# A change to a kernel

A Trainium2 kernel in raw Bass. Each change is traced through the code before it is run; then its result is given, and at the end why.

## The inputs

From the reference program:

~~~python
kernel_name = 'mk_decoder_postln_d1_seqx_r4_838ca9'
~~~

The reference program's inputs, by name, type and shape:

~~~text
x: float32 [2, 512, 1024]
ctx_4096: float32 [2, 1024, 1024]
L0_attn_in_proj_w: float32 [1024, 4096]
L0_attn_conv_w: float32 [2048, 4]
L0_attn_conv_b: float32 [2048]
L0_attn_x_proj_w: float32 [96, 2048]
L0_attn_dt_proj_w: float32 [2048, 64]
L0_attn_dt_bias: float32 [2048]
L0_attn_A_log: float32 [2048, 16]
L0_attn_D_param: float32 [2048]
L0_attn_out_proj_w: float32 [1024, 2048]
L0_attn_dt_ln_w: float32 [64]
L0_attn_B_ln_w: float32 [16]
L0_attn_C_ln_w: float32 [16]
L0_xattn_Wq: float32 [1536, 1024]
L0_xattn_Wk: float32 [384, 1024]
L0_xattn_Wv: float32 [384, 1024]
L0_xattn_Wo: float32 [1024, 1536]
L0_ffn_w1: float32 [3584, 1024]
L0_ffn_w1_scale: float32 [28, 8]
L0_ffn_w3: float32 [3584, 1024]
L0_ffn_w3_scale: float32 [28, 8]
L0_ffn_w2: float32 [1024, 3584]
L0_ffn_w2_scale: float32 [8, 28]
~~~

## The kernel

This version passes the check below. Parts that the changes do not touch are left out, as marked.

~~~python
from collections import namedtuple
from collections import namedtuple
from contextlib import ExitStack
import numpy as np
import concourse.bass as bass
from concourse import mybir
F32 = mybir.dt.float32
F32R = mybir.dt.float32r
ALU = mybir.AluOpType
ACT = mybir.ActivationFunctionType
AX_X = mybir.AxisListType.X
P = 128
B, L, H = 2, 512, 1024
TOK = B * L
HT = H // P
DIN, NS, R, KC = 2048, 16, 64, 4
IT = DIN // P
# ... lines 18 to 20 left out
NH, KV, HD = 16, 4, 96
G = NH // KV
S = CTX + L
# ... lines 24 to 29 left out
TOP = 229344
LINE = 512
# ... lines 32 to 36 left out
    def sem(self, name):
        self.sems.append(self.nc.alloc_semaphore(name))
        return self.sems[-1]
# ... lines 40 to 50 left out
class Arena:
    def __init__(self, nc, phase, at=BASE):
        self.nc, self.phase, self.at = nc, phase, at
    def __call__(self, name, shape, dt=F32):
# ... lines 55 to 58 left out
        assert self.at + size <= TOP, (self.phase, name, self.at + size - TOP)
        t = self.nc.alloc_sbuf_tensor_at(f"{self.phase}_{name}", list(shape), dt, offset=self.at)
        self.at += size
        return t
    def align(self):
        self.at += (BASE - self.at) % LINE
        return self
def f32(ap):
    return ap.bitcast(F32)
# ... lines 68 to 72 left out
Scan = namedtuple("Scan", "sync scalar vector gpsimd tensor load_parameters load_rows load_dt load_u load_xs product early")
class OutputSteps:
    AHEAD, ROUNDED = 2, 1
    def __init__(self, nc, res, d):
        def sem(n):
# ... lines 78 to 85 stand in the diff
        self.rest = last
        low = Arena(nc, "step", TOP - 4 * B * IT * L)
        self.wraw = [low("wraw0", [P, HT, KV * HD])]
        self.w_hi = [w_hi0, low("w_hi1", [P, H], F32R)]
        assert low.at <= TOP - 4 * B * IT * L + 4 * 4 * 2 * L
        self.wraw.append(last("wraw1", [P, HT, KV * HD]))
# ... lines 92 to 95 left out
        self.hi_done, self.lo_done, self.used = sem("hi_done"), sem("lo_done"), sem("used")
# ... lines 97 to 111 left out
    def round(self, act, n):
        s = n % 2
        if n >= 2:
            act.wait_ge(self.used, n - 1)
        act.wait_ge(self.w_ld[s], 16 * (n // 2 + 1))
        self.nc.scalar.activation(self.w_hi[s][:], self.w[s][:], ACT.Copy).then_inc(self.hi_done, 1)
        act.wait_ge(self.gated, n + 1)
        self.nc.scalar.activation(self.a_hi[s][:], self.a[s][:], ACT.Copy).then_inc(self.hi_done, 1)
    def remainders(self, dve, n):
# ... lines 121 to 124 left out
        self.nc.vector.tensor_tensor(self.a_lo[s][:], self.a[s][:], f32(self.a_hi[s][:]), ALU.subtract).then_inc(self.lo_done, 1)
class FirstLoads:
    FROM, KT, KH = 112 * 1024, NH * HD // P, NH * HD // P // 2
    HEAD = B * NH - 6
    def __init__(self, nc, res):
        at = Arena(nc, "first", BASE + self.FROM)
        self.wo = at("wo", [P, self.KH, P])
        at = Arena(nc, "first", BASE + self.FROM + 4 * 2 * TOK)
        self.a = at("a", [P, self.KT, L])
        assert at.at <= BASE + self.FROM + 4 * HT * TOK
        at = Arena(nc, "first", BASE + self.FROM - 4 * self.KH * P)
# ... lines 136 to 141 left out
def mamba_in(nc, res, d, ps_all, scan):
    sb = Arena(nc, "in")
    def sem(n):
        return res.sem("in_" + n)
    NT = 2 * IT - ZN
    ND = 4
    xc = nc.alloc_sbuf_tensor_at("xc", [P, B * IT, L], F32, offset=TOP - 4 * B * IT * L)
# ... lines 149 to 175 left out
    assert sb.at <= TOP - 4 * B * IT * L
# ... lines 177 to 202 left out
    def sync(sp):
# ... lines 204 to 212 left out
        for s in range(2):
            sp.dma_start(w[s][:], d["w_in"][s]).then_inc(w_ld[s], 16)
            for k in range(4 * s, 4 * s + 4):
                sp.dma_start(x[:, k], d["x_t"][k]).then_inc(x_ld[k], 16)
# ... lines 217 to 251 left out
    def scalar(act):
        def split_w(s, load):
            act.wait_ge(w_ld[s], load)
            nc.scalar.activation(w_hi[s][:], w[s][:], ACT.Copy).then_inc(w_hi_done, 1)
        def next_w(m, s):
            act.wait_ge(main_done, m)
            split_w(1 - s, 16 * (m // 2 + 1 + s))
        def gate(m, s):
            act.wait_ge(main_done, m + 1)
            nc.scalar.activation(xz[s][:, :, KC - 1:], ps[s], ACT.Copy).then_inc(left, 1)
        act.sem_inc(left, 1)
        split_w(0, 16)
        for k in range(HT):
            act.wait_ge(x_ld[k], 16)
            nc.scalar.activation(x_hi[:, k], x[:, k], ACT.Copy).then_inc(x_hi_done, 1)
        act.wait_ge(init_done, 3)
        with act.Fori(0, IT // 2) as j:
            for s in range(2):
# ... lines 270 to 273 left out
                nc.scalar.activation(xz[s][:, :, KC - 1:], ps[s], ACT.Copy).then_inc(left, 1)
# ... lines 275 to 279 left out
                nc.scalar.activation(xc_hi[s][:], xc4[:, :, m, :], ACT.Copy).then_inc(xc_hi_done, 1)
        next_w(IT, 0)
        act.wait_ge(xproj_done, XP_LAST)
        nc.scalar.activation(ssm, ps_xp, ACT.Copy).then_inc(ssm_done, 1)
# ... lines 284 to 314 left out
    def vector(dve):
        def split_w(s, n):
            dve.wait_ge(w_hi_done, n)
            nc.vector.tensor_tensor(w_lo[s][:], w[s][:], f32(w_hi[s][:]), ALU.subtract).then_inc(w_lo_done, 1)
# ... lines 319 to 326 left out
        split_w(0, 1)
# ... lines 328 to 331 left out
        with dve.Fori(0, IT // 2) as j:
            for s in range(2):
                m = 2 * j + s
                dve.wait_ge(main_done, m)
                split_w(1 - s, m + 2)
# ... lines 337 to 341 left out
                nc.vector.tensor_scalar(acc[s][:], xz[s][:, :, 0:L], cw[:, m, 0:1], cb[:, bass.ds(m, 1)],
                                        ALU.mult, ALU.add).then_inc(conv_step, 1)
                for t in range(1, KC):
                    a, o = (acc, pre) if t % 2 else (pre, acc)
                    dve.wait_ge(conv_step, 4 * m + t)
                    nc.vector.scalar_tensor_tensor(o[s][:], xz[s][:, :, t:t + L], cw[:, m, t:t + 1], a[s][:],
                                                   ALU.mult, ALU.add).then_inc(conv_step, 1)
# ... lines 349 to 352 left out
        split_w(1, NT)
# ... lines 354 to 361 left out
        for i in range(IT):
            dve.wait_ge(e_done, i + 1)
            dve.wait_ge(dt_done, i)
            nc.vector.tensor_scalar(ps_t, ee[i % ND][:], 1.0, -1.0, ALU.add, ALU.add).then_inc(t_done, 1)
# ... lines 366 to 369 left out
            nc.vector.scalar_tensor_tensor(dd[i % ND][:], ps_x[i % 3], 0.0, ll[i % ND][:],
                                           ALU.max, ALU.add).then_inc(r_done, 1)
# ... lines 372 to 375 left out
            nc.vector.tensor_tensor(dd[i % ND][:], dd[i % ND][:], ps_t, ALU.add).then_inc(dt_done, 1)
# ... lines 377 to 393 left out
    def tensor(pe):
        def main(m, s, between=None, at=0):
            pe.wait_ge(w_lo_done, m + 1)
            pe.wait_ge(left, m)
            for k in range(HT):
# ... lines 399 to 401 left out
                for b in range(B):
                    c = slice(b * L, (b + 1) * L)
# ... lines 404 to 442 left out
def mamba_scan(nc, res, d, ps_all, steps):
    def sem(n):
        return res.sem("scan_" + n)
# ... lines 446 to 453 left out
    KW = KV * HD
# ... lines 455 to 481 left out
    late = TOP - 4 * B * IT * L
# ... lines 483 to 502 left out
    last = Arena(nc, "scan", late)
# ... lines 504 to 569 left out
    def product(pool, n):
        it, k = divmod(n, NK)
# ... lines 572 to 581 left out
    def sync(sp, before, free_early):
# ... lines 583 to 585 left out
        def load_gated(g):
            c = slice(GN * g, GN * (g + 1))
# ... lines 588 to 590 left out
        sp.dma_start(wk[:], d["w_k"]).then_inc(wk_ld, 16)
        load_chunk(sp, 0)
        sp.dma_start(wv[:], d["w_v"]).then_inc(wv_ld, 16)
        load_chunk(sp, 1)
        for it in range(NIT):
            if it:
                store(it - 1)
            if it == 1:
                for k in range(HT):
                    sp.dma_start(x[:, k], d["x_t"][k]).then_inc(x_ld, 16)
# ... lines 601 to 625 left out
            if it == NIT - 4:
                sp.wait_ge(z_mm, NZ)
                for n in range(steps.AHEAD):
                    steps.load(sp, n)
# ... lines 630 to 635 left out
    def scalar(act, before):
        def diagonal(it):
            nc.scalar.activation(d_diag[it % 2][:], ident[:], ACT.Copy, scale=d_p[:, it % IT:it % IT + 1]).then_inc(diag_done, 1)
        def store_keys(q):
            c, i = divmod(q, KF)
            b, at = divmod(c * TOKS, CTX)
            act.wait_ge(k_mm, q + 1)
            act.wait_ge(k_st[q % 2], 16 * (q // 2))
            nc.scalar.activation(kb[q % 2][:], ps_x[:, 0:TOKS], ACT.Copy).then_inc(kb_done, 1)
            act.wait_ge(kb_done, q + 1)
            act.dma_start(d["k"][b, i * P:(i + 1) * P, at:at + TOKS], kb[q % 2][:]).then_inc(k_st[q % 2], 16)
        def store_values(q):
            b, at = divmod(q, CTX // P)
            act.wait_ge(v_mm, q + 1)
            act.wait_ge(v_st[q % 2], 16 * (q // 2))
            nc.scalar.activation(vb[q % 2][:], ps_x[:, 0:KW], ACT.Copy).then_inc(vb_done, 1)
# ... lines 652 to 654 left out
        def store_z(i, of):
            act.wait_ge(z_st[i % 2], 16 * (i // 2))
            nc.scalar.activation(zb[i % 2][:], ps_x, ACT.Copy).then_inc(zb_done, 1)
            act.wait_ge(zb_done, i + 1)
            act.dma_start(of, zb[i % 2][:]).then_inc(z_st[i % 2], 16)
        def copy_gate(q):
            b, m = divmod(q, ZN)
# ... lines 662 to 680 left out
        def after(it):
            act.wait_ge(summed, CG * NB * (it + 1))
            act.wait_ge(y_st[it % 2], 16 * (it // 2))
            nc.scalar.activation(yb[it % 2][:], ps_y, ACT.Copy).then_inc(epi_done, 1)
# ... lines 685 to 693 left out
        nc.scalar.activation(a_neg[:], a_exp[:], ACT.Copy, scale=-1.0).then_inc(a_done, 1)
        act.wait_ge(a_done, 1)
        diagonal(0)
        for n in range(NP):
            it, k = divmod(n, NK)
# ... lines 699 to 706 left out
            group, step = divmod(n - GATE_FIRST, GATE_EVERY)
# ... lines 708 to 724 left out
            nc.scalar.activation(at[:, L:L + 1], ident[:, 0:1], ACT.Copy, scale=0.0).then_inc(a_ready, 1)
        for n in range(steps.AHEAD):
            steps.silu(act, n)
# ... lines 728 to 730 left out
        for n in range(steps.ROUNDED):
            steps.round(act, n)
        after(NIT - 1)
    def vector(dve):
# ... lines 735 to 742 left out
        for n in range(NP):
# ... lines 744 to 748 left out
            nc.vector.tensor_tensor_scan(out[:], ps_a[n % SA], dbx[n % SL][:], 0.0, ALU.mult, ALU.add).then_inc(scanned, 1)
# ... lines 750 to 754 left out
        for n in range(steps.ROUNDED):
            steps.remainders(dve, n)
    def gpsimd(pool):
# ... lines 758 to 768 left out
        for n in range(NP):
# ... lines 770 to 773 left out
            group, step = divmod(n - GATE_FIRST, GATE_EVERY)
            if 0 <= group < IT // GN and 0 < step - GATE_EVERY // 2 <= GN:
                gate(GN * group + step - GATE_EVERY // 2 - 1)
        for n in range(steps.AHEAD):
            steps.product(pool, n)
    def tensor(pe, before):
# ... lines 780 to 792 left out
        def key_unit(q, ks):
            c, i = divmod(q, KF)
# ... lines 795 to 800 left out
        def value_unit(q, ks):
            c, i = divmod(q, CV)
# ... lines 803 to 822 left out
        for t in range(NSUM):
            it, m = divmod(t, NB)
            if m == 0:
# ... lines 826 to 829 left out
                for c in range(CG):
                    strip = slice(c * CW, (c + 1) * CW)
# ... lines 832 to 847 left out
def mamba(nc, res, d, steps):
    ps_all = res.bank("mamba_ps", [P, 8, L])[:]
    scan = mamba_scan(nc, res, d, ps_all, steps)
    early = Phase(nc)
    first = mamba_in(nc, early, d, ps_all, scan)
    with nc.Block() as block:
        @block.sync
        def _(sp):
# ... lines 856 to 858 left out
        def _(act):
# ... lines 860 to 862 left out
        def _(dve):
# ... lines 864 to 866 left out
        def _(pool):
# ... lines 868 to 870 left out
        def _(pe):
            first.tensor(pe)
            scan.tensor(pe, first)
class Norm:
    def __init__(self, nc, res, phase, v, mean_w, eps, sq, std, rstd, ps_mean, ps_var, summed=False, shared=0, like=None, squares_of=None):
        def sem(n):
            return res.sem(f"{phase}_ln_{n}")
# ... lines 878 to 885 left out
        self.const_set = like.const_set if like else sem("const_set")
# ... lines 887 to 893 left out
    def constants(self):
        self.nc.vector.memset(self.mean_w[:], 1.0 / H).then_inc(self.const_set, 1)
        self.nc.vector.memset(self.eps[:, 0:1], LN_EPS).then_inc(self.const_set, 1)
# ... lines 897 to 899 left out
    def add(self, dve, m):
        dve.wait_ge(self.set, 2)
        dve.wait_ge(self.total_done, m)
        self.nc.vector.tensor_tensor(self.total[:], self.total[:], self.tile(m), ALU.add).then_inc(self.total_done, 1)
    def mean(self, pe):
        pe.wait_ge(self.const_set, 2)
        pe.wait_ge(self.total_done, HT)
        for b in range(self.parts):
            last = self.nc.tensor.matmul(self.ps_mean[:, b], self.mean_w[:], self.total[:, b], start=True, stop=True)
        last.then_inc(self.mean_done, 1)
# ... lines 910 to 919 left out
    def add_square(self, dve, m):
# ... lines 921 to 923 left out
        self.nc.vector.tensor_tensor(self.sq_total[:], self.sq_total[:], self.sq[m % 2][:], ALU.add).then_inc(self.sq_used, 1)
    def add_pairs(self, dve):
        for i in range(2):
            m = HT // 2 + 2 * i
            dve.wait_ge(self.sq_done, m + 2)
            self.nc.vector.tensor_tensor(self.sq_of[m][:], self.sq_of[m][:], self.sq_of[m + 1][:], ALU.add).then_inc(self.pair_done, 1)
# ... lines 930 to 951 left out
    def table(self, act):
        act.wait_ge(self.const_set, 2)
        self.nc.scalar.activation(self.eps[:, 1:2], self.eps[:, 0:1], ACT.Sqrt).then_inc(self.const_set, 1)
    def squares(self, act, tiles):
        for m in tiles:
# ... lines 957 to 999 left out
def project_norm_qkv(nc, res, d, ps, heads, steps):
    sb = Arena(nc, "mid")
    def sem(n):
        return res.sem("mid_" + n)
    KT = IT
    NSTEP = KT
    KW = KV * HD
# ... lines 1007 to 1010 left out
    wk_hi, wk_lo, wv_hi, wv_lo = (sb(n, [P, HT, KW], F32R) for n in ("wk_hi", "wk_lo", "wv_hi", "wv_lo"))
    kb = [sb(f"kb{s}", [P, L]) for s in range(KF)]
    vb = [sb(f"vb{s}", [P, KW]) for s in range(2)]
    qb = [sb(f"qb{s}", [P, B, L]) for s in range(2)]
# ... lines 1015 to 1021 left out
    sq = [sb(f"sq{s}", [P, L]) for s in range(2)]
    std = [sb(f"std{b}", [P, L]) for b in range(B)]
    rstd = [sb(f"rstd{b}", [P, L]) for b in range(B)]
    std_col = [sb(f"std_col{b}", [P, VT]) for b in range(B)]
# ... lines 1026 to 1037 stand in the diff
    q_st = [sem(f"q_st{s}") for s in range(2)]
    tile_done, v_done = sem("tile_done"), sem("v_done")
    kv_hi_done, kv_lo_done = sem("kv_hi_done"), sem("kv_lo_done")
    const_set, table_set = sem("const_set"), sem("table_set")
    total_done = [sem(f"total_done{b}") for b in range(B)]
# ... lines 1043 to 1048 left out
    var_done, var_col_done = sem("var_done"), sem("var_col_done")
    std_done, std_col_done = sem("std_done"), sem("std_col_done")
    rstd_done, rstd_col_done = sem("rstd_done"), sem("rstd_col_done")
    x1_done = sem("x1_done")
    k_mm, v_mm, kb_done, vb_done = sem("k_mm"), sem("v_mm"), sem("kb_done"), sem("vb_done")
# ... lines 1054 to 1059 stand in the diff
        def store_keys(b):
            for i in range(KF):
                sp.wait_ge(kb_done, KF * b + i + 1)
                sp.dma_start(d["k"][b, i * P:(i + 1) * P, CTX:CTX + L], kb[i][:]).then_inc(k_st, 16)
        def store_x1(b):
            for m in range(HT):
                sp.wait_ge(x1_done, HT * b + m + 1)
                sp.dma_start(d["x1"][m, :, b * L:(b + 1) * L], one(b, m)).then_inc(x1_st, 16)
        def load_wq(m):
            sp.dma_start(wq[m % 2][:], d["w_q"][m]).then_inc(wq_ld[m % 2], 16)
# ... lines 1070 to 1082 stand in the diff
        store_x1(0)
# ... lines 1084 to 1094 stand in the diff
                    sp.wait_ge(v_st[s], 16 * B * VT // 2)
                    sp.wait_ge(q_st[s], 16)
                heads.load_first(sp)
        sp.wait_ge(x1_st, 16 * B * HT)
# ... lines 1099 to 1109 stand in the diff
            nc.scalar.activation(sq[m % 2][:] if m else sq_total[b][:], one(b, m), ACT.Square).then_inc(sq_done[b], 1)
        def roots(b):
            act.wait_ge(var_col_done, b + 1)
            nc.scalar.activation(std_col[b][:], ps_c[:, VT * b:VT * (b + 1)], ACT.Sqrt, bias=eps[:, 0:1]).then_inc(std_col_done, 1)
            act.wait_ge(var_done, b + 1)
            nc.scalar.activation(std[b][:], ps_m[:, b], ACT.Sqrt, bias=eps[:, 0:1]).then_inc(std_done, 1)
        def values(b, i):
# ... lines 1117 to 1121 left out
            nc.scalar.activation(vb[n % 2][:], ps_v[:, n % 2, 0:KW], ACT.Copy, scale=rstd_col[b][:, i:i + 1]).then_inc(vb_done, 1)
# ... lines 1123 to 1125 left out
        def split_wq(m):
            act.wait_ge(wq_ld[m % 2], 16 * (m // 2) + 16)
            act.wait_ge(v_done, HT)
            if m >= 2:
                act.wait_ge(q_mm, B * (m - 1))
            nc.scalar.activation(wq_hi[m % 2][:], wq[m % 2][:], ACT.Copy).then_inc(wq_hi_done, 1)
        for n in range(NSTEP):
            if n >= steps.AHEAD:
# ... lines 1134 to 1141 stand in the diff
            split_and_square(0, m)
        roots(0)
        for m in range(HT):
            split_and_square(1, m)
# ... lines 1146 to 1152 left out
            values(1, i)
        for m in range(2, QF):
            split_wq(m)
            if m == 5:
# ... lines 1157 to 1172 stand in the diff
            dve.wait_ge(v_done, HT * b + m + 1)
            if m > 1:
                dve.wait_ge(total_done[b], m - 1)
            nc.vector.tensor_tensor(total[b][:], total[b][:] if m > 1 else one(b, 0), one(b, m), ALU.add).then_inc(total_done[b], 1)
        def center(b):
            dve.wait_ge(mean_done[b], 1)
# ... lines 1179 to 1184 stand in the diff
                                            ALU.subtract).then_inc(h_lo_done[b], 1)
        def reciprocals(b):
            dve.wait_ge(std_col_done, b + 1)
            nc.vector.reciprocal(rstd_col[b][:], std_col[b][:]).then_inc(rstd_col_done, 1)
# ... lines 1189 to 1200 left out
        def query(m):
            if m >= 2:
                dve.wait_ge(q_st[m % 2], 16 * (m // 2))
            for b in range(B):
                dve.wait_ge(q_mm, B * m + b + 1)
                nc.vector.tensor_tensor(qb[m % 2][:, b], rstd[b][:], ps_q[:, m % 2, b], ALU.mult).then_inc(qb_done, 1)
        nc.vector.memset(mean_w[:], 1.0 / H).then_inc(const_set, 1)
        nc.vector.memset(eps[:, 0:1], LN_EPS).then_inc(const_set, 1)
# ... lines 1209 to 1222 stand in the diff
        keys(0)
        center(1)
        for m in range(2):
            split_wq(m)
# ... lines 1227 to 1242 left out
    def gpsimd(pool):
        def add_squares(b):
            for m in range(1, HT):
# ... lines 1246 to 1248 left out
                nc.gpsimd.tensor_tensor(sq_total[b][:], sq_total[b][:], sq[m % 2][:], ALU.add).then_inc(sq_used[b], 1)
# ... lines 1250 to 1255 left out
        for n in range(steps.AHEAD, NSTEP):
            steps.product(pool, n)
# ... lines 1258 to 1262 left out
    def tensor(pe):
        def step(n):
            s, k = n % 2, n
            pe.wait_ge(steps.lo_done, 2 * n + 2)
            for m in range(HT):
                c = slice(m * P, (m + 1) * P)
# ... lines 1269 to 1274 stand in the diff
            pe.wait_ge(total_done[b], HT - 1)
            nc.tensor.matmul(ps_m[:, b], mean_w[:], total[b][:], start=True, stop=True).then_inc(mean_done[b], 1)
# ... lines 1277 to 1282 stand in the diff
            last.then_inc(var_col_done, 1)
            nc.tensor.matmul(ps_m[:, b], mean_w[:], sq_total[b][:], start=True, stop=True).then_inc(var_done, 1)
        def keys(b, at, between):
            if b:
                pe.wait_ge(kb_done, KF * b)
            for k in range(HT):
# ... lines 1289 to 1291 left out
                for i in range(KF):
                    c = slice(i * P, (i + 1) * P)
                    last = three_passes(nc, ps_k[:, i], wk_hi[:, k, c], wk_lo[:, k, c], h_hi[b][:, k], h_lo[b][:, k],
# ... lines 1295 to 1297 left out
        def values(b):
            for i in range(VT):
# ... lines 1300 to 1302 left out
                c = slice(i * P, (i + 1) * P)
                for k in range(HT):
                    last = three_passes(nc, ps_v[:, n % 2, 0:KW], h_hi[b][:, k, c], h_lo[b][:, k, c],
                                        wv_hi[:, k], wv_lo[:, k], k == 0, k == HT - 1)
                last.then_inc(v_mm, 1)
        def query(m):
            pe.wait_ge(wq_lo_done, m + 1)
            if m >= 2:
                pe.wait_ge(qb_done, B * (m - 1))
            for b in range(B):
                for k in range(HT):
                    last = three_passes(nc, ps_q[:, m % 2, b], wq_hi[m % 2][:, k], wq_lo[m % 2][:, k],
                                        h_hi[b][:, k], h_lo[b][:, k], k == 0, k == HT - 1)
                last.then_inc(q_mm, 1)
        def mean_and_variance():
            mean(1)
# ... lines 1319 to 1329 stand in the diff
        values(1)
        for b in range(B):
            pe.wait_ge(std_done, b + 1)
            pe.wait_ge(std_col_done, b + 1)
        pe.wait_ge(kb_done, B * KF)
# ... lines 1335 to 1342 left out
    def banks_free(pe, t):
        if t == 0:
            pe.wait_ge(qb_done, B * (QF - 1))
        if t == 4:
            pe.wait_ge(qb_done, B * QF)
    return Queries(sync, scalar, vector, gpsimd, tensor, banks_free)
def attention(nc, res, d, ps, attn, ahead):
    def sem(n):
        return res.sem("at_" + n)
# ... lines 1352 to 1367 left out
    k_hi, k_lo, v_hi, v_lo = zip(*((m(f"k_hi{s}", [P, S], F32R), m(f"k_lo{s}", [P, S], F32R),
                                    m(f"v_hi{s}", [P, ST, P], F32R), m(f"v_lo{s}", [P, ST, P], F32R))
                                   for s, m in enumerate((early, low))))
    q_hi, q_lo = zip(*((m(f"q_hi{s}", [P, L], F32R), m(f"q_lo{s}", [P, L], F32R))
# ... lines 1372 to 1374 left out
    late = Arena(nc, "at", TOP - 4 * 4 * HT * L + 1024).align()
# ... lines 1376 to 1385 left out
    id_ld, id_done, k_ld, v_ld = sem("id_ld"), sem("id_done"), sem("k_ld"), sem("v_ld")
# ... lines 1387 to 1397 left out
    def load_kv(sp, w):
        sp.dma_start(k[:], d["k"].rearrange("b (g e) s -> (b g) e s", g=KV)[w]).then_inc(k_ld, 16)
        sp.dma_start(v[:], d["v"].rearrange("b g p t d -> (b g) p t d")[w]).then_inc(v_ld, 16)
# ... lines 1401 to 1425 left out
    def sync(sp, free_early):
        load_q(sp, 2)
        for hd in range(NHD):
            w, g = divmod(hd, G)
# ... lines 1430 to 1443 left out
    def split_kv(act, w, part):
        s = w % 2
        if part < 3:
            c = slice(part * L, (part + 1) * L)
            act.wait_ge(k_ld, 16 * (w + 1))
            nc.scalar.activation(k_hi[s][0:HD, c], k[:, c], ACT.Copy).then_inc(k_hi_done, 1)
        else:
            c = slice((part - 3) * ST // 3, (part - 2) * ST // 3)
            act.wait_ge(v_ld, 16 * (w + 1))
            nc.scalar.activation(v_hi[s][:, c, 0:HD], v[:, c], ACT.Copy).then_inc(v_hi_done, 1)
    def round_queries(act, hd):
        act.wait_ge(q_ld[hd % 2], 16 * (hd // 2 + 1))
        nc.scalar.activation(q_hi[hd % NQ][0:HD], q[hd % 2][:], ACT.Copy).then_inc(q_hi_done, 1)
    def row(act, hd):
# ... lines 1458 to 1460 left out
        nc.scalar.activation(q_lo[hd % NQ][HD:HD + 1], ps_t[HD:HD + 1], ACT.Copy).then_inc(row_done, 1)
    def round_first(act):
# ... lines 1463 to 1469 left out
        nc.scalar.activation(ident_r[:], ident[:], ACT.Copy).then_inc(id_done, 1)
        round_queries(act, 1)
    def scalar(act):
        for hd in range(NHD):
            w, g = divmod(hd, G)
            for t in range(ST):
# ... lines 1476 to 1483 left out
                nc.scalar.activation(p_hi[t % NSL][:], p[t % NSL][:], ACT.Copy).then_inc(p_hi_done, 1)
                if t == 6 and hd + 2 < NHD:
                    round_queries(act, hd + 2)
                if (g, t) in SPLIT_AT and w + 1 < NW:
                    if (w, g, t) == (0, *SPLIT_AT[0]):
                        act.wait_ge(pool_set, POOL_SET)
                    split_kv(act, w + 1, SPLIT_AT.index((g, t)))
# ... lines 1491 to 1542 left out
    def vector(dve):
        for hd in range(NHD):
            w, g = divmod(hd, G)
# ... lines 1546 to 1600 left out
    def tensor(pe, banks_free):
        def scores(hd, t):
# ... lines 1603 to 1606 left out
            c = slice(t * P, (t + 1) * P)
# ... lines 1608 to 1610 left out
        def values(n):
            hd, t = divmod(n, ST)
# ... lines 1613 to 1620 left out
        for hd in range(NHD):
            w, g = divmod(hd, G)
# ... lines 1623 to 1626 left out
            for t in range(ST):
# ... lines 1628 to 1632 left out
                if t in MAX_AT and hd + 1 < NHD:
                    maximum(pe, hd + 1, MAX_AT.index(t))
# ... lines 1635 to 1641 left out
def heads_and_feed_forward(nc, res, d, steps, carried, attn, out, ahead):
# ... lines 1643 to 1645 left out
    first = project_norm_qkv(nc, early, d, ps, heads, steps)
    with nc.Block() as block:
        @block.sync
        def _(sp):
# ... lines 1650 to 1655 left out
        def _(act):
# ... lines 1657 to 1660 left out
        def _(dve):
# ... lines 1662 to 1665 left out
        def _(pool):
# ... lines 1667 to 1670 left out
        def _(pe):
# ... lines 1672 to 1674 left out
def attention_out_feed_forward(nc, res, d, ps, heads, attn, out, ahead):
    KT = NH * HD // P
    KH = KT // 2
    NLB = 2 * HT
    HK = HT // 2
# ... lines 1680 to 1682 left out
    sb = Arena(nc, "ff")
    def sem(n):
        return res.sem("ff_" + n)
    attn_at = Arena(nc, "ff_attn", sb.at)
    a_hi, a_lo = zip(*((attn_at(f"a_hi{b}", [P, KT, L], F32R), attn_at(f"a_lo{b}", [P, KT, L], F32R)) for b in range(B)))
# ... lines 1688 to 1703 left out
    hs_hi, hs_lo = zip(*((hs_at(f"hi{s}", [P, L], F32R), hs_at(f"lo{s}", [P, L], F32R)) for s in range(NX)))
# ... lines 1705 to 1718 left out
    assert act_at.at <= sb.at and sb.at <= TOP - 4 * 4 * HT * L + 1024
    a_raw = [ahead.a, Arena(nc, "ff_raw", sb.at)("a_raw", [P, KT, L])]
# ... lines 1721 to 1751 left out
    at = {hq: n for n, hq in enumerate(order)}
    sums = [sum(q in (1, 2, 3, 4) for _, q in order[:n + 1]) for n in range(NP)]
# ... lines 1754 to 1771 left out
    a_ld = [sem(f"a_ld{i}") for i in range(KT // 2)]
    wo_ld = [sem(f"wo_ld{s}") for s in range(2)]
    v_ld = [sem(f"v_ld{i}") for i in range(HK)]
    a_hi_done, a_lo_done = sem("a_hi_done"), sem("a_lo_done")
    wo_hi_done, wo_lo_done, wo_used = sem("wo_hi_done"), sem("wo_lo_done"), sem("wo_used")
    v_done, sc_ld = sem("v_done"), sem("sc_ld")
# ... lines 1778 to 1798 left out
    halves = [slice(i * L // 2, (i + 1) * L // 2) for i in range(2)]
# ... lines 1800 to 1802 left out
    def sync(sp):
        def load_a(b, pair):
            c = slice(2 * pair, 2 * pair + 2)
            sp.dma_start(a_raw[b][:, c], attn[c, :, b].rearrange("i p l -> p i l")).then_inc(a_ld[pair], 16)
        def load_v(i):
            c = slice(2 * i, 2 * i + 2)
            sp.dma_start(y[:, c], d["x1"][c].rearrange("m p t -> p m t")).then_inc(v_ld[i], 16)
# ... lines 1810 to 1860 left out
        sp.wait_ge(a_lo_done, KT // 2)
# ... lines 1862 to 1887 left out
        store_x(0, slice(0, HT), 0)
        for i in range(2):
            ln_x[1].wait_tile(sp, HK * i + HK - 1)
            store_x(1 + i, slice(HK * i, HK * (i + 1)), 1)
# ... lines 1892 to 1927 left out
    def scalar(act):
        def split_wo(n):
# ... lines 1930 to 1934 left out
            nc.scalar.activation(wo_hi[n % 2][:], raw_wo(n)[:], ACT.Copy).then_inc(wo_hi_done, 1)
        def split_a(b, pair):
            c = slice(2 * pair, 2 * pair + 2)
# ... lines 1938 to 1941 left out
            nc.scalar.activation(a_hi[b][:, c], a_raw[b][:, c], ACT.Copy).then_inc(a_hi_done, 1)
        def round_x(q, wait, ks=range(HK)):
            for k in ks:
                wait(q, k)
                nc.scalar.activation(x_hi[q][:, k], x_block(q, k), ACT.Copy).then_inc(x_hi_done, 1)
# ... lines 1947 to 1949 left out
        def t_ready(q, k):
            act.wait_ge(xt_done, HK * (1, 2, 4, 6).index(q) + k + 1)
        def round_w(n):
# ... lines 1953 to 1957 left out
            else:
                act.wait_ge(a_lo_done, KT)
# ... lines 1960 to 1963 left out
            nc.scalar.activation(w_hi[n % NW][:], left(h, q), ACT.Copy).then_inc(w_hi_done, 1)
        def keep_p0(h):
# ... lines 1966 to 1969 left out
            nc.scalar.activation(kept_p0(h)[:], bank(h, 0), ACT.Copy).then_inc(p0_done, 1)
# ... lines 1971 to 1981 left out
        def round_down(n):
            act.wait_ge(ar_ld[n % NX], 16 * (n // NX + 1))
            act.wait_ge(mm, NP + n - NW + 1)
            nc.scalar.activation(w_hi[(NP + n) % NW][:].rearrange("p k m -> p (k m)"), ar[n % NX][:],
                                 ACT.Copy).then_inc(w_hi_done, 1)
            act.wait_ge(hr_ld[n % NX], 16 * (n // NX + 1))
            act.wait_ge(mm, NP + n - NX + 1 if n >= NX else at[2 * NJ - 1, 0] + 1)
            nc.scalar.activation(hs_hi[n % NX][:], hr[n % NX][:], ACT.Copy).then_inc(hs_hi_done, 1)
# ... lines 1990 to 2012 left out
        for i in range(3, KT // 2):
            split_a(0, i)
        for n in range(2, NLB + 2):
            split_wo(n)
            if n in (9, 13, 15):
                i = (9, 13, 15).index(n)
# ... lines 2019 to 2072 left out
        for n in range(ND):
            if n + NX < ND:
                round_down(n + NX)
            if n == NJ - 1:
                act.wait_ge(mm, NP + NJ)
                act.wait_ge(ac_st, 16 * NM * NJ)
                for i in range(HK):
                    nc.scalar.activation(v[i][:], ps[:, sets[0][i]], ACT.Copy).then_inc(du_done, 1)
# ... lines 2081 to 2095 left out
    def vector(dve):
# ... lines 2097 to 2099 left out
        def add_o(b, m):
            dve.wait_ge(wo_used, NLB * b + 2 * m + 2)
            c = ln_x[b].tile(m)
            nc.vector.tensor_tensor(c, c, ps_o[m % 2].unsqueeze(1), ALU.add).then_inc(v_done, 1)
            dve.wait_ge(v_done, HT * b + m + 1)
            ln_x[b].add(dve, m)
        def split_a(b, pair):
            c = slice(2 * pair, 2 * pair + 2)
            dve.wait_ge(a_hi_done, KT // 2 * b + pair + 1)
            nc.vector.tensor_tensor(a_lo[b][:, c], a_raw[b][:, c], f32(a_hi[b][:, c]), ALU.subtract).then_inc(a_lo_done, 1)
# ... lines 2110 to 2118 left out
        def sum_w(n):
# ... lines 2120 to 2129 left out
            of, op, than = {1: (a21, ALU.add, a22), 2: (s, ALU.subtract, a11), 3: (a12, ALU.subtract, s),
# ... lines 2131 to 2137 left out
        def add_u2(h):
            dve.wait_ge(mm, at[h, 2] + 1)
            dve.wait_ge(p0_done, h + 1)
            nc.vector.tensor_tensor(u2[h % 2][:], bank(h, 2), kept_p0(h)[:], ALU.add).then_inc(u2_done, 1)
            dve.wait_ge(u2_done, h + 1)
            nc.vector.tensor_tensor(u4[h % 2][:], bank(h, 1), u2[h % 2][:], ALU.add).then_inc(u4_done, 1)
        def add_12(h):
            dve.wait_ge(mm, at[h, 3] + 1)
            dve.wait_ge(u4_done, h + 1)
            nc.vector.tensor_tensor(bank(h, 3), bank(h, 3), u4[h % 2][:], ALU.add).then_inc(c12_done, 1)
        def add_22(h):
# ... lines 2149 to 2151 left out
            nc.vector.tensor_tensor(u3[:], bank(h, 4), u2[h % 2][:], ALU.add).then_inc(u3_done, 1)
            dve.wait_ge(u3_done, h + 1)
            nc.vector.tensor_tensor(bank(h, 1), bank(h, 1), u3[:], ALU.add).then_inc(c22_done, 1)
        def add_11(h):
            dve.wait_ge(mm, at[h, 5] + 1)
            dve.wait_ge(p0_done, h + 1)
            nc.vector.tensor_tensor(bank(h, 5), bank(h, 5), kept_p0(h)[:], ALU.add).then_inc(c11_done, 1)
        def add_21(h):
            dve.wait_ge(mm, at[h, 6] + 1)
            nc.vector.tensor_tensor(bank(h, 6), bank(h, 6), u3[:], ALU.add).then_inc(c21_done, 1)
# ... lines 2162 to 2180 left out
        def take(r):
            dve.wait_ge(mm, NP + NJ * (r + 1))
            for i in range(HK):
                p = ps[:, sets[r % 2][i]]
                if r == 1:
                    dve.wait_ge(y_ld, 16)
                    t = y_tile(HK + i, 1)
                    nc.vector.tensor_tensor(t, t, p, ALU.add).then_inc(y22_done, 1)
                    t = y_tile(i, 1)
                    nc.vector.tensor_tensor(t, t, p, ALU.add).then_inc(y12_done, 1)
                elif r in (2, 4):
# ... lines 2192 to 2196 left out
                    nc.vector.tensor_tensor(v[i][:], v[i][:], p, ALU.add).then_inc(du_done, 1)
                elif r == 3:
                    dve.wait_ge(y12_done, 2 * HK)
                    t = y_tile(i, 1)
                    nc.vector.tensor_tensor(t, t, p, ALU.add).then_inc(y12_done, 1)
                elif r == 5:
                    dve.wait_ge(y11_done, HK)
                    t = y_tile(i, 0)
                    nc.vector.tensor_tensor(t, t, p, ALU.add).then_inc(y11_done, 1)
# ... lines 2206 to 2220 left out
        for i in range(3, KT // 2):
# ... lines 2222 to 2229 left out
        for m in range(HT):
            if m % 2 == 0:
                dve.wait_ge(v_ld[m // 2], 16)
# ... lines 2233 to 2236 left out
            if m in (3, 5, 6):
                i = (3, 5, 6).index(m)
# ... lines 2239 to 2326 left out
        for n in range(ND):
            r, k = divmod(n, NJ)
# ... lines 2329 to 2336 left out
        for i in range(HK):
# ... lines 2338 to 2340 left out
            nc.vector.tensor_tensor(t, t, ps[:, sets[0][i]], ALU.add).then_inc(y21_done, 1)
            dve.wait_ge(y21_done, HK + i + 1)
            dve.wait_ge(tot_done[0], HK - 1 + i)
            nc.vector.tensor_tensor(total[0][:], total[0][:], y_tile(HK + i, 0), ALU.add).then_inc(tot_done[0], 1)
# ... lines 2345 to 2358 left out
    def gpsimd(pool):
# ... lines 2360 to 2373 left out
        def sum_w2(j, i):
# ... lines 2375 to 2381 left out
            of, op, than = ((a21, ALU.add, a22), (v[0][:], ALU.subtract, a11), (a12, ALU.subtract, v[1][:]),
                            (a11, ALU.subtract, a21))[i]
            nc.gpsimd.tensor_tensor(v[i][:], of, than, op).then_inc(v_sum, 1)
        def add_u(m, b, done):
            t = y_tile(m, b)
            nc.gpsimd.tensor_tensor(t, t, v[m % HK][:], ALU.add).then_inc(done, 1)
        def add_total(b, m):
# ... lines 2389 to 2391 left out
            nc.gpsimd.tensor_tensor(total[b][:], of, y_tile(m, b), ALU.add).then_inc(tot_done[b], 1)
# ... lines 2393 to 2429 left out
        for m in range(1, HT):
# ... lines 2431 to 2434 left out
            nc.gpsimd.tensor_tensor(total_sq[1][:], of[:], sq2[m % 2][:], ALU.add).then_inc(sq_used[1], 1)
# ... lines 2436 to 2443 left out
    def tensor(pe):
        def product_o(b, m, s):
            pe.wait_ge(wo_lo_done, NLB * b + 2 * m + s + 1)
            for k in range(KH):
                kk = s * KH + k
                if m == 0 and k % 2 == 0:
                    pe.wait_ge(a_lo_done, KT // 2 * b + kk // 2 + 1)
                last = three_passes(nc, ps_o[m % 2], wo_hi[s][:, k], wo_lo[s][:, k], a_hi[b][:, kk], a_lo[b][:, kk],
                                    kk == 0, kk == KT - 1)
            last.then_inc(wo_used, 1)
        def bank_free(n):
            earlier = [e for e in range(n) if banks[e] == banks[n]]
            if not earlier:
                if banks[n] in (0, 1):
                    pe.wait_ge(v_done, 2 * HT)
# ... lines 2459 to 2468 left out
        def product(n):
# ... lines 2470 to 2472 left out
            for k in range(HK):
# ... lines 2474 to 2477 left out
                if n == 0 and k == 2:
                    ln_x[1].mean(pe)
            last.then_inc(mm, 1)
        def down(n, i):
            r, k = divmod(n, NJ)
# ... lines 2483 to 2488 left out
        for m in range(HT):
            if m >= 2:
                pe.wait_ge(v_done, m - 1)
            for s in range(2):
                product_o(0, m, s)
        for m in range(HT):
            pe.wait_ge(v_done, HT + m - 1)
            for s in range(2):
                product_o(1, m, s)
                if (m, s) == (0, 1):
                    ln_x[0].mean(pe)
# ... lines 2500 to 2508 left out
        for n in range(ND - NX):
            r, k = divmod(n, NJ)
# ... lines 2511 to 2543 left out
def decoder_layer(nc, d):
# ... lines 2545 to 2554 left out
    steps = OutputSteps(nc, carried, d)
    phase(mamba, d, steps)
    loads = Phase(nc)
    ahead = FirstLoads(nc, loads)
    phase(heads_and_feed_forward, d, steps, carried, attn, d["out"], ahead)
    loads.release()
def kernel(**inputs):
# ... lines 2562 to 2565 left out
    def tiles(w, mt, kt, split=1):
# ... lines 2567 to 2572 left out
    arrays = {
        "x_t": x.reshape(HT, P, TOK),
        "w_in": tiles(a[m + "in_proj_w"].T, 2 * IT, HT),
# ... lines 2576 to 2585 left out
        "w_out_t": tiles(a[m + "out_proj_w"], HT, IT),
        "ctx": a["ctx_4096"].reshape(B, CTX // L, L, HT, P).transpose(0, 1, 4, 3, 2).reshape(-1, P, HT, L),
        "w_q": tiles(a[q + "Wq"], NH * HD // P, HT),
        "w_k": a[q + "Wk"].reshape(KV * HD, HT, P).transpose(2, 1, 0),
        "w_v": a[q + "Wv"].reshape(KV * HD, HT, P).transpose(2, 1, 0),
        "w_o": tiles(a[q + "Wo"], HT, NH * HD // P, split=2),
        "w_1": tiles(a[f + "w1"], FT, HT),
        "w_3": tiles(a[f + "w3"], FT, HT),
# ... lines 2594 to 2608 left out
~~~

## The check

Each version is built for the chip and then run in the instruction-level simulator with its race detector on. The run must end, and the outputs must be finite and agree with the reference within bounds. A version can fail by a data race, a semaphore race, a deadlock, NaN or inf, wrong values, a read of memory that it has not written, or a refusal by the build. The simulator fills memory that was never written with NaN and refuses most reads of bytes that still belong to an earlier tile.

## Change 1, to the kernel above

~~~diff
--- before.py
+++ after.py
@@ -78,8 +78,8 @@
             return res.sem("step_" + n)
         self.nc, self.d = nc, d
         last = Arena(nc, "step", TOP - 4 * B * IT * L + 4 * 4 * 2 * L)
+        self.a_hi, self.a_lo = ([last(f"{n}{s}", [P, L], F32R) for s in range(2)] for n in ("a_hi", "a_lo"))
         self.a, self.gate = ([last(f"{n}{s}", [P, L]) for s in range(2)] for n in ("a", "gate"))
-        self.a_hi, self.a_lo = ([last(f"{n}{s}", [P, L], F32R) for s in range(2)] for n in ("a_hi", "a_lo"))
         w0, w_hi0, w_lo0 = last("w0", [P, H]), last("w_hi0", [P, H], F32R), last("w_lo0", [P, H], F32R)
         self.w = [w0, last("w1", [P, H])]
         assert last.at <= TOP - 4 * B * IT * L + 4 * 4 * 2 * L + 4 * HT * TOK
@@ -1026,12 +1026,15 @@
     rstd_col = [sb(f"rstd_col{b}", [P, VT]) for b in range(B)]
     assert sb.at <= TOP - 4 * B * IT * L
     wraw = steps.wraw
+    sb.at = TOP - 4 * B * IT * L - LINE
     sb.align()
-    h_hi, h_lo = zip(*((sb(f"h_hi{b}", [P, HT, L], F32R), sb(f"h_lo{b}", [P, HT, L], F32R)) for b in range(B)))
+    h_hi, h_lo = [None] * B, [None] * B
+    for b in reversed(range(B)):
+        h_hi[b], h_lo[b] = sb(f"h_hi{b}", [P, HT, L], F32R), sb(f"h_lo{b}", [P, HT, L], F32R)
     ps_m, ps_k, ps_v, ps_c = ps[:, 0:2], ps[:, 2:2 + KF], ps[:, 5:7], ps[:, 7]
     ps_q = ps[:, 0:4].rearrange("p (s b) l -> p s b l", s=2)
-    v_ld, o_ld = sem("v_ld"), sem("o_ld")
-    wraw_ld = [sem(f"wraw_ld{s}") for s in range(2)]
+    v_ld, o_ld = [sem(f"v_ld{i}") for i in range(HT // 2)], [sem(f"o_ld{i}") for i in range(2)]
+    wraw_ld = [[sem(f"wraw_ld{s}_{i}") for i in range(2)] for s in range(2)]
     wq_ld = [sem(f"wq_ld{s}") for s in range(2)]
     k_st, x1_st = sem("k_st"), sem("x1_st")
     v_st = [sem(f"v_st{s}") for s in range(2)]
@@ -1054,6 +1057,10 @@
     wq_hi_done, wq_lo_done = sem("wq_hi_done"), sem("wq_lo_done")
     q_mm, qb_done = sem("q_mm"), sem("qb_done")
     q_out = d["q"].rearrange("b (m p) l -> m p b l", p=P)
+    RAW_AT, X_AT, O_AT, SPLIT_FROM = (2, 3, 7, 10), (4, 6, 8, 11), (5, 9), (6, 10)
+    NQW, FIRST = 4, 5
+    def quarter(i):
+        return slice(HT // NQW * i, HT // NQW * (i + 1))
     def one(b, m):
         return v[:, m, b * L:(b + 1) * L]
     def sync(sp):
@@ -1070,13 +1077,18 @@
         for n in range(NSTEP):
             if n >= steps.AHEAD:
                 steps.load(sp, n)
-            if n in (3, 7):
-                sp.dma_start(wraw[n // 4][:], d[("w_k", "w_v")[n // 4]]).then_inc(wraw_ld[n // 4], 16)
-            if n in (3, 4, 5, 6):
-                for m in range(2 * (n - 3), 2 * (n - 3) + 2):
-                    sp.dma_start(v[:, m], d["x_t"][m]).then_inc(v_ld, 16)
-            if n == 6:
-                sp.dma_start(o[:], d["o"].rearrange("m p l -> p m l")).then_inc(o_ld, 16)
+            if n in RAW_AT:
+                b, i = divmod(RAW_AT.index(n), 2)
+                c = slice(HT // 2 * i, HT // 2 * (i + 1))
+                sp.dma_start(wraw[b][:, c], d[("w_k", "w_v")[b]][:, c]).then_inc(wraw_ld[b][i], 16)
+            if n in X_AT:
+                i = X_AT.index(n)
+                c = slice(2 * i, 2 * i + 2)
+                sp.dma_start(v[:, c], d["x_t"][c].rearrange("m p t -> p m t")).then_inc(v_ld[i], 16)
+            if n in O_AT:
+                i = O_AT.index(n)
+                c = slice(HT // 2 * i, HT // 2 * (i + 1))
+                sp.dma_start(o[:, c], d["o"][c].rearrange("m p l -> p m l")).then_inc(o_ld[i], 16)
         for m in range(2):
             load_wq(m)
         store_keys(0)
@@ -1084,11 +1096,11 @@
         store_x1(1)
         store_keys(1)
         for m in range(QF):
-            sp.wait_ge(qb_done, B * (m + 1))
-            sp.dma_start(q_out[m], qb[m % 2][:]).then_inc(q_st[m % 2], 16)
             if m + 2 < QF:
                 sp.wait_ge(wq_lo_done, m + 1)
                 load_wq(m + 2)
+            sp.wait_ge(qb_done, B * (m + 1))
+            sp.dma_start(q_out[m], qb[m % 2][:]).then_inc(q_st[m % 2], 16)
             if m == 2:
                 sp.wait_ge(k_st, 16 * B * KF)
                 for s in range(2):
@@ -1099,11 +1111,13 @@
         for s in range(2):
             sp.wait_ge(q_st[s], 16 * QF // 2)
     def scalar(act):
-        def split_w(b):
-            act.wait_ge(wraw_ld[b], 16)
-            nc.scalar.activation((wk_hi, wv_hi)[b][:], wraw[b][:], ACT.Copy).then_inc(kv_hi_done, 1)
+        def split_w(b, i):
+            act.wait_ge(wraw_ld[b][2 * i // NQW], 16)
+            nc.scalar.activation((wk_hi, wv_hi)[b][:, quarter(i)], wraw[b][:, quarter(i)], ACT.Copy).then_inc(kv_hi_done, 1)
         def split_and_square(b, m):
             act.wait_ge(c_done[b], m + 1)
+            if b == 0 and m == 0:
+                act.wait_ge(steps.used, KT - 1)
             nc.scalar.activation(h_hi[b][:, m], one(b, m), ACT.Copy).then_inc(h_hi_done[b], 1)
             if m > 2 or (b and m):
                 act.wait_ge(sq_used[b if m > 2 else 0], m - 2 if m > 2 else HT - 1)
@@ -1134,8 +1148,9 @@
                 steps.silu(act, n)
             if n >= steps.ROUNDED:
                 steps.round(act, n)
-            if n in (6, 10):
-                split_w(n // 4 - 1)
+            for b in range(2):
+                if SPLIT_FROM[b] <= n < SPLIT_FROM[b] + NQW:
+                    split_w(b, n - SPLIT_FROM[b])
         act.wait_ge(const_set, 2)
         nc.scalar.activation(eps[:, 1:2], eps[:, 0:1], ACT.Sqrt).then_inc(table_set, 1)
         for m in range(HT):
@@ -1157,16 +1172,16 @@
                 heads.round_first(act)
         heads.row(act, 0)
     def vector(dve):
-        def split_w(b):
-            dve.wait_ge(kv_hi_done, b + 1)
-            nc.vector.tensor_tensor((wk_lo, wv_lo)[b][:], wraw[b][:], f32((wk_hi, wv_hi)[b][:]),
+        def split_w(b, i):
+            dve.wait_ge(kv_hi_done, NQW * b + i + 1)
+            nc.vector.tensor_tensor((wk_lo, wv_lo)[b][:, quarter(i)], wraw[b][:, quarter(i)], f32((wk_hi, wv_hi)[b][:, quarter(i)]),
                                     ALU.subtract).then_inc(kv_lo_done, 1)
         def add_first(m):
-            dve.wait_ge(v_ld, 16 * HT)
-            dve.wait_ge(o_ld, 16)
+            dve.wait_ge(v_ld[m // 2], 16)
+            dve.wait_ge(o_ld[2 * m // HT], 16)
             nc.vector.tensor_tensor(one(0, m), one(0, m), o[:, m], ALU.add).then_inc(v_done, 1)
-        def add():
-            for m in range(HT):
+        def add(tiles):
+            for m in tiles:
                 dve.wait_ge(tile_done, m + 1)
                 nc.vector.tensor_tensor(one(1, m), one(1, m), ps[:, m], ALU.add).then_inc(v_done, 1)
         def sum_tile(b, m):
@@ -1179,6 +1194,10 @@
             for m in range(HT + 1):
                 if m < HT:
                     nc.vector.tensor_tensor(one(b, m), one(b, m), ps_m[:, b], ALU.subtract).then_inc(c_done[b], 1)
+                if m == 1 and b == 0:
+                    dve.wait_ge(steps.used, KT - 1)
+                if m == HT - 1 and b == 0:
+                    dve.wait_ge(tile_done, HT)
                 if m:
                     dve.wait_ge(h_hi_done[b], m)
                     nc.vector.tensor_tensor(h_lo[b][:, m - 1], one(b, m - 1), f32(h_hi[b][:, m - 1]),
@@ -1209,14 +1228,16 @@
         for n in range(NSTEP):
             if n >= steps.ROUNDED:
                 steps.remainders(dve, n)
-            if n in (6, 10):
-                split_w(n // 4 - 1)
+            for b in range(2):
+                if SPLIT_FROM[b] <= n < SPLIT_FROM[b] + NQW:
+                    split_w(b, n - SPLIT_FROM[b])
             if KT - HT <= n:
                 add_first(n - KT + HT)
             if KT - HT < n:
                 sum_tile(0, n - KT + HT)
-        add()
+        add(range(FIRST))
         center(0)
+        add(range(FIRST, HT))
         for m in range(1, HT):
             sum_tile(1, m)
         reciprocals(0)
@@ -1269,6 +1290,10 @@
                 last = three_passes(nc, ps[:, m], steps.w_hi[s][:, c], steps.w_lo[s][:, c], steps.a_hi[s][:], steps.a_lo[s][:], k == 0, k == KT - 1)
                 if k == KT - 1:
                     last.then_inc(tile_done, 1)
+                    if m == FIRST:
+                        pe.wait_ge(const_set, 2)
+                        pe.wait_ge(v_done, HT + 2)
+                        mean(0)
             if k < KT - 1:
                 last.then_inc(steps.used, 1)
         def mean(b):
@@ -1277,6 +1302,7 @@
         def variance(b):
             pe.wait_ge(sq_used[b], HT - 1)
             pe.wait_ge(h_lo_done[b], HT)
+            pe.wait_ge(v_done, B * HT)
             for i in range(VT):
                 last = nc.tensor.matmul(ps_c[:, VT * b + i:VT * b + i + 1], sq_total[b][:, i * P:(i + 1) * P], mean_w[:, 0:1],
                                         start=True, stop=True)
@@ -1319,11 +1345,8 @@
             variance(0)
         for n in range(NSTEP):
             step(n)
-        pe.wait_ge(const_set, 2)
-        pe.wait_ge(v_done, HT + 2)
-        mean(0)
-        pe.wait_ge(kv_lo_done, 2)
-        pe.wait_ge(v_done, B * HT)
+        pe.wait_ge(kv_lo_done, 2 * NQW)
+        pe.wait_ge(v_done, HT + FIRST)
         keys(0, HT - 1, mean_and_variance)
         values(0)
         keys(1, 3, lambda: variance(1))
~~~

### Trace

1. The diff in order.
 - `OutputSteps`: `a_hi`/`a_lo` are placed before `a`/`gate`.
 - Arena: `sb.at` is set to TOP-65536-512 and aligned; `h_*[1]` now lies below `h_*[0]`.
 - Semaphores: `v_ld` becomes 4, `o_ld` 2, `wraw_ld` 2x2. New constants and `quarter`.
 - Sync: split loads at n in `RAW_AT`, `X_AT`, `O_AT`; `load_wq(m + 2)` moves ahead of the q store.
 - Scalar and vector: `split_w` in quarters, `steps.used` waits, per-load waits, `add` in two parts around `center(0)`, and a `tile_done` wait in `center`.
 - Tensor: `mean(0)` runs inside step 15 after tile 5; `variance` waits `v_done` 16; the head of `keys(0)` waits `kv_lo_done` 8 and `v_done` 13.

2. Step addresses. X = 229344-65536 = 163808. `low`: `wraw0` is 8x384x4 = 12288 bytes, 163808..176096; `w_hi1` ends at 180192. `last` starts at 180192: `a_hi` and `a_lo` end at 188384, `a` and `gate` at 196576, `w0` at 200672, `w_hi0` at 204768, `w_lo0` at 208864, `w1` at 212960. The assert bound is 180192+32768 = 212960, met exactly as before. `wraw1` ends at 225248. The placement of `w_lo[1]` is left out; 4096 bytes after `wraw1` would end at 229344, exactly TOP.

3. Does the swap of `a`/`gate` with `a_hi`/`a_lo` expose live scan data? All eight tiles stay within the same 16384 bytes, in the range the assert sizes as 4*HT*TOK. The printed loads begin after `sp.wait_ge(z_mm, NZ)`. Silu, product and rounding follow the loads through semaphores, so the swap adds no earlier write to the range.

4. Where do the h tiles fall? The aligned start is S = X-d with d in 1..512 unless BASE is congruent to X. `h_hi[1]` is S..S+16384, `h_lo[1]` ends at 196576-d, `h_hi[0]` at 212960-d, `h_lo[0]` at 229344-d, inside TOP. Could the reset of `sb.at` overlap `rstd_col`? Earlier code aligned up from `sb.at` and 65536 bytes still fitted below TOP, so its aligned start was at most X. For an X that is not aligned, that start is at most the new S, so the small tiles end below S. BASE is in left-out lines; an aligned X would leave this unproved, with d = 512.

5. `center(0)` now starts while step 15 still runs on PE. What can PE still read? Slot 1: `w_hi1`, `w_lo1`, `a_hi1` (182240..184288) and `a_lo1` (186336..188384). `h_hi[0]` spans 196576-d..212960-d and misses the a tiles, because of the swap, and misses `w_hi1`. It covers `w_hi0` and `w_lo0`, last read in step 14. `steps.used` is incremented for k < 15, so 15 means step 14 is done; act waits `steps.used, KT - 1` before its first h_hi write. Raw `w1` and the tail of `gate1` were read before `lo_done` reached its step-15 value, which PE awaited before `mean(0)`; act reaches the write through `mean_done` and `c_done`. Those overlaps are ordered.

6. `h_lo[0]`: tiles 0..5 cover 212960-d..225248-d, over the tail of `w1` and over `wraw1`. Act read `wraw1` before `kv_hi_done` 8, which DVE awaited; DVE's own reads at n = 10..13 precede its step-15 `lo_done`, which PE awaited before `mean(0)`, and DVE awaits `mean_done` before it writes. Tile 6 starts at 225248-d, where `w_lo1` would begin. The loop writes tile m-1, so tile 6 is written at m = 7, after `dve.wait_ge(tile_done, HT)`. Tile 5 ends at or below 225248. The wait matches the arithmetic exactly.

7. `h_*[1]` covers `wraw0`, `w_hi1`, the a tiles and most of `gate`. `center(1)` comes after `center(0)`, whose m = 7 wait proves all step-15 matmuls complete. Act writes `h_hi[1]` only after `c_done[1]`. Ordered.

8. Deadlock question for `mean(0)` inside step 15. After tile 5 (`tile_done` 6) PE waits `v_done` 10. DVE has 8 from `add_first` and needs `tile_done` 1 and 2 for 9 and 10. `total_done[0]` 7 comes from `sum_tile(0, 7)` at n = 15, before `add`. PE then goes on with tiles 6 and 7. DVE needs `mean_done`, then `h_hi_done` from act, then `tile_done` 8, which PE gives with no further DVE wait. Act's squares need `sq_used[0]` from the pool, whose products are already past. No cycle.

9. PSUM. `mean(0)` writes bank 0; tile 0 was consumed by `v_done` 9. DVE then reads bank 0 while PE writes banks 6 and 7. The start flag clears bits only in its own bank, as the Trainium skill's PSUM page states, so tiles 6 and 7 keep their partial sums. `keys(0)` uses banks 2..4 and waits `v_done` 13, which means tiles 0..4 are added. DVE still reads banks 5..7 then. `mean(1)` writes bank 1 after `total_done[1]` 7. `variance(0)` waits `v_done` 16 before writing bank 7, and `h_lo_done` 8 before overwriting bank 0. `values(0)` uses banks 5 and 6 after it. No shared bank is open.

10. Loads. n = 2,3,7,10 give (b,i) = (0,0),(0,1),(1,0),(1,1). Quarters wait `wraw_ld[b][0,0,1,1]`: n = 12 needs the load issued at n = 10. `add_first(6)` at n = 14 waits `v_ld[3]`, issued at n = 11; `add_first(4)` at n = 12 waits `o_ld[1]`, issued at n = 9; m = 0 at n = 8 waits loads of n = 4 and 5. Each semaphore gets one DMA and is awaited at 16, the full count that the DMA page demands. Slices of two or four tiles have matching shapes on both sides.

11. Quarters: act increments `kv_hi_done` 8 times, DVE waits 4b+i+1 and gives `kv_lo_done` 8, which PE awaits. Quarters are two k-tiles each, 4x2 = 8, so all of `wk` and `wv` is covered.

12. Sync reorder: `load_wq(m + 2)` waits `wq_lo_done` m+1, so both readers of `wq[m % 2]` are done. Query m needs that same split anyway, so the wait cannot depend on the q store that now follows it. At m = 2 the first two stores are still issued before the `q_st` waits.

13. Semaphores grow by six, and the total in use is not printed. `h` may also end higher than before, beside attention tiles whose placement is left out; nothing printed shows a collision.

14. Forecast: the riskiest new access is the write of `h_lo[0]` tile 6 over the step's last weights during step 15, closed by `dve.wait_ge(tile_done, HT)`; `h_hi[0]` is closed by the `steps.used` wait. No printed line leaves a fault, so a pass is expected, with residual doubt on BASE and left-out placements.

Verdict before the run: it passes the check (chance of passing: 82 in 100).

### Result

The version passed the check.

## Why change 1 passed

A near version failed with a data race:

~~~text
RaceCondition: Single-core race (core 0)
WRITE(mid_h_hi0_7879) without proper synchronization with prior op READ(step_a_lo1_56) which is PE instruction #2698, but this WRITE is only synchronized with PE instructions through #2693.
Prior Instruction I-19560 :  PE Matmult out=[dt.float32@heads_ps_set+3584:[[4096, 128], [1, 512]]] in=[dt.float32r@step_a_lo1_56_set:[[512, 128], [1, 512]], dt.float32r@step_w_hi1_62_set+896:[[1024, 128], [1, 128]]] start_tensor_calc=False stop_tensor_calc=False tile_size=(128, 128) tile_position=(0, 0) 
[cut]
~~~

From that version to this one:

~~~diff
--- before.py
+++ after.py
@@ -79,6 +79,6 @@
         self.nc, self.d = nc, d
         last = Arena(nc, "step", TOP - 4 * B * IT * L + 4 * 4 * 2 * L)
+        self.a_hi, self.a_lo = ([last(f"{n}{s}", [P, L], F32R) for s in range(2)] for n in ("a_hi", "a_lo"))
         self.a, self.gate = ([last(f"{n}{s}", [P, L]) for s in range(2)] for n in ("a", "gate"))
-        self.a_hi, self.a_lo = ([last(f"{n}{s}", [P, L], F32R) for s in range(2)] for n in ("a_hi", "a_lo"))
         w0, w_hi0, w_lo0 = last("w0", [P, H]), last("w_hi0", [P, H], F32R), last("w_lo0", [P, H], F32R)
         self.w = [w0, last("w1", [P, H])]
@@ -1027,4 +1027,5 @@
     assert sb.at <= TOP - 4 * B * IT * L
     wraw = steps.wraw
+    sb.at = TOP - 4 * B * IT * L - LINE
     sb.align()
     h_hi, h_lo = [None] * B, [None] * B
~~~

The place most likely to break is `h_hi[0]`, which `center(0)` lets ACT write while PE still runs step 15. `act.wait_ge(steps.used, KT - 1)` proves only step 14 done, since `steps.used` rises only for `k < KT - 1`. Step 15 still reads slot 1, so placement must keep `a_lo1` clear.

In the passing version `a_lo1` ends at 188384. `sb.at = TOP - 4 * B * IT * L - LINE` followed by `sb.align()` puts `h_hi[0]` at 196064 or higher. The two are disjoint.

The near version placed `a` and `gate` first, so `a_lo1` was 194528..196576. It also lacked the reset, so its exact h start depends on unprinted tile sizes. Its message names `mid_h_hi0` against `step_a_lo1`. The reader's output offset 3584 and weight offset 896 identify bank 7 and tile 7 in slot 1. The write was synchronized with PE only through #2693, likely `mean(0)`, issued before tile 7.

By the placement arithmetic, the reset alone would still overlap the end of `a_lo1`; not run. The swap alone would depend on the unprinted start; not run.

The deciding rule comes from code and message: a buffer in SBUF may be overwritten only after its readers are ordered before the write, or if their bytes are disjoint.

On a chip. No chip run of this version is shown, and a pass in the simulator leaves that open.

The trace in hindsight. The forecast was right, and step 5 decided it: `h_hi[0]` "misses the a tiles, because of the swap".

Step 4 is false in "d in 1..512 unless BASE is congruent to X": in that case d is 512, inside the range.

Step 14 is false in "`h_hi[0]` is closed by the `steps.used` wait": that wait reaches step 14 only, and the step-15 readers are excluded by placement, as step 5 had said.

Steps 2, 6 and 14 rest partly on the unprinted place of `w_lo[1]`; steps 4 and 13 name unprinted sizes, BASE and attention placements. The pass settles for the simulator that the semaphore count builds and that these placements cause no detected fault. The exact address of `w_lo[1]` stays unprinted.

To carry over. When a phase starts writing before the previous phase's last matmul step ends, compute the byte ranges of that step's live slot against each new write, and check which step each semaphore wait actually proves complete.
